# A change to a kernel

A Trainium2 kernel in Tile. Each change is traced through the code before it is run; then its result is given, and at the end why.

## The inputs

From the reference program:

~~~python
kernel_name = 'mk_decoder_postln_d1_seqx_r2_0d2d95'
~~~

The reference program's inputs, by name, type and shape:

~~~text
x: float32 [8, 512, 512]
ctx_1024: float32 [8, 512, 512]
mask_BxS2_bf1: bool [8, 512]
L0_attn_ln_w: float32 [512]
L0_attn_ln_b: float32 [512]
L0_attn_in_proj_w: float32 [512, 2048]
L0_attn_conv_w: float32 [1024, 4]
L0_attn_conv_b: float32 [1024]
L0_attn_x_proj_w: float32 [1024, 64]
L0_attn_dt_proj_w: float32 [32, 1024]
L0_attn_dt_proj_b: float32 [1024]
L0_attn_A_log: float32 [1024, 16]
L0_attn_D_param: float32 [1024]
L0_attn_out_proj_w: float32 [1024, 512]
L0_attn_res_scale: float32 [1]
L0_xattn_Wq: float32 [512, 512]
L0_xattn_bq: float32 [512]
L0_xattn_Wk: float32 [512, 512]
L0_xattn_bk: float32 [512]
L0_xattn_Wv: float32 [512, 512]
L0_xattn_bv: float32 [512]
L0_xattn_Wo: float32 [512, 512]
L0_xattn_bo: float32 [512]
L0_ffn_wg: float32 [32, 512]
L0_ffn_w1: float32 [32, 512, 512]
L0_ffn_w2: float32 [32, 512, 512]
L0_ffn_w3: float32 [32, 512, 512]
L0_ffn_sw1: float32 [512, 512]
L0_ffn_sw2: float32 [512, 512]
L0_ffn_sw3: float32 [512, 512]
~~~

## The kernel

This version passes the check below. Parts that the changes do not touch are left out, as marked.

~~~python
from contextlib import ExitStack
from itertools import chain
import concourse.bass as bass
import concourse.tile as tile
from concourse import mybir
from concourse.masks import make_identity
F32 = mybir.dt.float32
I32 = mybir.dt.int32
U8 = mybir.dt.uint8
AF = mybir.ActivationFunctionType
ALU = mybir.AluOpType
AX = mybir.AxisListType
PSUM = bass.MemoryType.PSUM
DRAM = bass.MemoryType.DRAM
P = 128
B, S, D = 8, 512, 512
DC = D // P
EPS = 1e-5
LN_EXP = "natural_log_exp_and_others"
DI = 1024
NST = 16
RANK = 32
CC = DI // P
T = 256
NT_ = T // P
NG = NST // 4
NQ = 4
QP = P // NQ
NB = 4
NPB = 3
HS = S // 2
NH = 16
HD = 32
SC = S // P
E = 32
K = 4
G = 8
EG = E // G
LG = 4
N = B * S
CAP = int(1.25 * N * K / E)
SLOTS = E * CAP
CJ = CAP // P
HALF = CAP // 2
COLS = (256, 224, HALF, 288)
ROW = D + E + 1
def layernorm(nc, pool, tiles, outs, name, wait=lambda part: part, then=None):
    n = len(tiles)
    mv = pool.tile([P, n, 2], F32, tag=f"{name}mv")
    for j, t in enumerate(tiles):
        st = pool.tile([P, 6], F32, tag=f"{name}st")
        nc.vector.bn_stats(st, t)
        nc.vector.bn_aggr(mv[:, j, :], st)
    v = pool.tile([P, n], F32, tag=f"{name}v")
    nc.vector.tensor_scalar(v, mv[:, :, 1], EPS, None, ALU.add)
    def roots():
        r = pool.tile([P, n], F32, tag=f"{name}r")
        nc.scalar.activation(r, v, AF.Ln)
        nc.scalar.activation(r, r, AF.Exp, scale=-0.5)
        def scaled():
            m = pool.tile([P, n], F32, tag=f"{name}m")
            nc.vector.tensor_tensor(m, v, r, ALU.mult)
            nc.vector.tensor_tensor(m, m, r, ALU.mult)
            nc.vector.tensor_scalar(m, m, -0.5, 1.5, ALU.mult, ALU.add)
            nc.vector.tensor_tensor(r, r, m, ALU.mult)
            less = pool.tile([P, n], F32, tag=f"{name}less")
            nc.vector.scalar_tensor_tensor(less, mv[:, :, 0], -1.0, r, ALU.mult, ALU.mult)
            for j, (t, o) in enumerate(zip(tiles, outs)):
                nc.scalar.activation(o, t, AF.Identity, bias=less[:, j : j + 1], scale=r[:, j : j + 1])
            if then:
                then()
        return wait(scaled)
    return wait(roots)
def layers(ctx, tc, a, x1d, filld, based, xbuf, arm):
    nc = tc.nc
    mp = ctx.enter_context(tc.tile_pool(name="l_mamba", bufs=1))
    bcp = ctx.enter_context(tc.tile_pool(name="l_bc", bufs=2 * NST // NG))
    cp = ctx.enter_context(tc.tile_pool(name="l_const", bufs=1))
    sm = ctx.enter_context(tc.tile_pool(name="l_small", bufs=2))
    gm = ctx.enter_context(tc.tile_pool(name="l_gate", bufs=1))
    p1 = ctx.enter_context(tc.tile_pool(name="l_p1", bufs=1))
    p2 = ctx.enter_context(tc.tile_pool(name="l_p2", bufs=2))
    p3 = ctx.enter_context(tc.tile_pool(name="l_p3", bufs=2))
    dp = ctx.enter_context(tc.tile_pool(name="l_dram", bufs=2, space=DRAM))
    psm = ctx.enter_context(tc.tile_pool(name="l_psm", bufs=2, space=PSUM))
    psy = ctx.enter_context(tc.tile_pool(name="l_psy", bufs=1, space=PSUM))
    pss = ctx.enter_context(tc.tile_pool(name="l_pss", bufs=2, space=PSUM))
    pso = ctx.enter_context(tc.tile_pool(name="l_pso", bufs=1, space=PSUM))
    ident = cp.tile([P, P], F32, name="l_ident")
    make_identity(nc, ident)
    def const(name, shape, src):
        t = cp.tile(shape, F32, name=f"l_{name}")
        nc.sync.dma_start(t, src)
        return t
    def rows(w):
        return w.rearrange("(c p) f -> p c f", p=P)
    def pieces():
# ... lines 98 to 107 left out
        for n, src in enumerate(order + [None]):
            nxt = None
            if src is not None:
                nxt = mp.tile([P, 4 * 2 * P], F32, tag="wm", name="wm", bufs=3).rearrange(
# ... lines 112 to 117 left out
    def begun(it):
        first = next(it)
        return chain([first], it)
    x0 = mp.tile([P, NT_, D], F32, tag="xt", name="xt")
# ... lines 122 to 128 left out
    w_dt = cp.tile([2 * RANK, DI], F32, name="l_w_dt")
# ... lines 130 to 135 left out
    bq = cp.tile([P, DC], F32, name="l_bq")
    bk = cp.tile([P, DC], F32, name="l_bk")
    bv = cp.tile([P, DC], F32, name="l_bv")
    wg = cp.tile([P, DC, E], F32, name="l_wg")
    aneg = cp.tile([P, CC, NQ, NG], F32, name="l_aneg")
    conv_tail = cp.tile([P, CC, 3], F32, name="l_conv_tail")
    state = cp.tile([P, CC // 2, NG, 2, NB], F32, name="l_state")
    nothing = cp.tile([P, NB, 1], F32, name="l_nothing")
    nc.gpsimd.memset(nothing, 0.0)
    das = [mp.tile([P, NB, T + 1], F32, name=f"l_da{i}") for i in range(2)]
    for da in das:
        nc.gpsimd.memset(da[:, :, 0:1], 0.0)
    ones = cp.tile([P, P], F32, name="l_ones")
    nc.gpsimd.memset(ones, 1.0)
    fold = cp.tile([P, QP], F32, name="l_fold")
# ... lines 151 to 155 left out
    before = cp.tile([P, P], F32, name="l_before")
# ... lines 157 to 159 left out
    lower = cp.tile([P, G, G], F32, name="l_lower")
# ... lines 161 to 169 left out
    masked = cp.tile([P, SC, E + K], F32, name="l_masked")
    nc.gpsimd.memset(masked[:, :, E:], -2.0)
    tops = cp.tile([P, SC, 8], F32, name="l_tops")
    first = cp.tile([P, E], F32, name="l_first")
    nc.gpsimd.iota(first, pattern=[[CAP, E]], base=-SLOTS, channel_multiplier=0, allow_small_or_imprecise_dtypes=True)
    first = first.unsqueeze(1).to_broadcast([P, SC, E])
    taken = cp.tile([P, SC + 1, E], F32, name="l_taken")
    nc.gpsimd.memset(taken, 0.0)
    qas, kas = [], []
    for i in range(NPB):
        qas.append(cp.tile([P, S], F32, name=f"l_qa{i}"))
        kas.append(cp.tile([P, S + HS], F32, name=f"l_ka{i}"))
# ... lines 182 to 184 left out
    va = cp.tile([P, SC, NH // 2, 3 * HD], F32, name="l_va")
    nc.gpsimd.memset(va[:, :, :, HD : 2 * HD], 1.0)
    def big(tag, name):
        return p1.tile([P, SC * (ROW if tag == "s1" else D)], F32, tag=tag, name=name)
    def quad(tag, name):
        return big(tag, name)[:, 0 : DC * S].rearrange("p (c t) -> p c t", c=DC)
# ... lines 191 to 193 left out
    def clear(e):
        nc.sync.dma_start(
            xbuf[e * CAP : (e + 1) * CAP, :].rearrange("(j p) d -> p j d", p=P),
            zero.unsqueeze(1).to_broadcast([P, CJ, ROW]),
        )
# ... lines 199 to 213 left out
    left, clock = [], []
    def wait(part):
        return (clock[0] + 3 if clock else 0), part
    def behind(part):
        return (clock[0] + 3 - (clock[0] + 2) % 3 if clock else 0), part
    def settle(force=False):
        due, later = [], []
        for x in left:
            (due if force or not clock or x[0] <= clock[0] else later).append(x)
        for _, part in due:
            rest = part()
            if rest:
                later.append(rest if isinstance(rest, tuple) else (0, rest))
        left[:] = later
        return due
    def dry(force=True):
        while settle(force):
            pass
    def load_x(b, t, f):
        f["xt"] = xt = mp.tile([P, NT_, D], F32, tag="xt", name="xt")
        nc.sync.dma_start(xt, a["x"][b, t * T : (t + 1) * T, :].rearrange("(j p) d -> p j d", p=P))
    def norm_x(f):
        xt = f["xt"]
        xs = [xt[:, j, :] for j in range(NT_)]
        return layernorm(nc, sm, xs, xs, "ln1", wait)
    def flip_x(q, f):
        if q == 0:
            f["xnT"], f["xs"] = mp.tile([P, DC, T], F32, tag="xnT", name="xnT"), {}
        xn, xnT = f["xt"], f["xnT"]
        ps = psm.tile([P, 2, T], F32, tag="mm", name="ps_t")
# ... lines 244 to 247 left out
        def scaled():
            for i in range(2):
                dc = 2 * q + i
                nc.scalar.activation(
                    xnT[:, dc, :], ps[:, i, :], AF.Identity, bias=lnb[:, dc : dc + 1], scale=lnw[:, dc : dc + 1]
                )
        return scaled
    def project(f, name):
        w = next(piece)
        ps = psm.tile([P, 2, T], F32, tag="mm", name=name)
# ... lines 258 to 267 left out
    def convolve(t, q, f):
        c0 = 2 * q
        ps = project(f, "ps_x")
        def first_tap():
            xp = mp.tile([P, 2, T + 3], F32, tag="xp", name="xp")
# ... lines 273 to 279 left out
            f["xs"][q] = xs = mp.tile([P, 2, T], F32, tag="xs", name="xs", bufs=5)
# ... lines 281 to 285 left out
            def other_taps():
                for i in range(2):
                    acc = xs[:, i, :]
                    for k in range(1, 4):
                        nc.vector.scalar_tensor_tensor(
                            acc, xp[:, i, k : k + T], cw[:, c0 + i, k : k + 1], acc, ALU.mult, ALU.add
                        )
            return wait(other_taps)
        return first_tap
    def gate_x(q, f):
        if q == 0:
            f["zs"] = mp.tile([P, CC, T], F32, tag="zs", name="zs")
        ps = project(f, "ps_z")
        return lambda: nc.scalar.copy(f["zs"][:, 2 * q : 2 * q + 2, :], ps) and None
    def silu(*tiles):
        for v in tiles:
            tc.keep_in_program_order(nc.scalar.activation(v, v, AF.Silu))
        tc.keep_in_program_order(nc.scalar.preload_act_table_set(LN_EXP))
    def x_proj(f):
        psd = psm.tile([P, 2, T], F32, tag="mm", name="ps_d")
        for c in range(CC):
            nc.tensor.matmul(
                psd[0:64, 0, :], w_x[:, c, :], f["xs"][c // 2][:, c % 2, :], start=(c == 0), stop=(c == CC - 1)
            )
        def spill():
            f["xd"] = xd = mp.tile([64, T], F32, tag="xd", name="xd")
            nc.scalar.copy(xd, psd[0:64, 0, :])
            f["scr"] = scr = dp.tile([2 * NST, T], F32, tag="scr", name="scr")
            nc.sync.dma_start(scr, xd[RANK : RANK + 2 * NST, :])
        return spill
    def bcast(f, g):
        got = []
        for r0 in (g, NST + g):
            t = bcp.tile([P, T], F32, tag="bc", name="bc")
            src = f["scr"].rearrange("(n s g) t -> n g s t", n=2, s=NQ)[r0 // NST, r0 % NST]
            nc.sync.dma_start(t, src.unsqueeze(0).to_broadcast([QP, NQ, T]))
            got.append(t.unsqueeze(1).to_broadcast([P, NB, T]))
        f["bc", g] = got
    def repeat(f, q, what, jj):
        f["rep", what, q, jj] = to = mp.tile([P, 2, 2, T], F32, tag="rep", name="rep", bufs=5)
        for j in range(2):
            r0 = (2 * jj + j) * QP
            src = f["ready", q][what][r0 : r0 + QP].rearrange("c i t -> c (i t)")
            nc.sync.dma_start(
                to[:, j].rearrange("p i t -> p (i t)"), src.unsqueeze(1).to_broadcast([QP, NQ, 2 * T])
            )
    def prepare(q, f):
        ps = psm.tile([P, 2, T], F32, tag="mm", name="ps_dt")
# ... lines 334 to 338 left out
        def exponentials():
            u = mp.tile([P, 2, T], F32, tag="u", name="u")
            dt = mp.tile([P, 2, T], F32, tag="dt", name="dt")
# ... lines 342 to 346 left out
            l = mp.tile([P, 2, T + 3], F32, tag="xp", name="l")[:, :, 0:T]
            nc.scalar.activation(l, u, AF.Ln, bias=1.0)
            w = dtx = mp.tile([P, 2, T], F32, tag="dtx", name="dtx")
            nc.scalar.activation(w, u, AF.Identity, bias=1.0)
            def both():
                nc.vector.scalar_tensor_tensor(w, w, -1.0, u, ALU.add, ALU.subtract)
                nc.vector.tensor_tensor(l, l, w, ALU.subtract)
                nc.vector.tensor_tensor(dt, dt, l, ALU.add)
                nc.vector.tensor_tensor(dtx, dt, f["xs"][q], ALU.mult)
                f["ready", q] = dt, dtx
                return wait(timesD)
            def timesD():
                for i in range(2):
                    c = 2 * q + i
                    nc.scalar.activation(
                        f["xs"][q][:, i, :], f["xs"][q][:, i, :], AF.Identity, scale=dpar[:, c : c + 1]
                    )
            return wait(both)
        return exponentials
    def decays(f, q, g, jj, da):
        dt = f["rep", 0, q, jj]
        for n in range(NB):
            j, i = n // 2, n % 2
            nc.scalar.activation(
                da[:, n, 1:], dt[:, j, i, :], AF.Exp, scale=aneg[:, 2 * q + i, 2 * jj + j, g : g + 1]
            )
    def carry(t, q, g, jj):
        last = state[:, q, g, jj].unsqueeze(2)
        h = mp.tile([P, NB, T + 1], F32, tag="h", name="h", bufs=6)
        nc.scalar.copy(h[:, :, 0:1], last if t else nothing)
        return h
    def steps_in(f, q, g, jj, h):
        dtx = f.pop(("rep", 1, q, jj)) if g == NG - 1 else f["rep", 1, q, jj]
        nc.vector.tensor_tensor(
            h[:, :, 1:], dtx.rearrange("p j i t -> p (j i) t"), f["bc", g][0], ALU.mult
        )
    def scan(da, h):
        flat = h.rearrange("p n t -> p (n t)")
        nc.vector.tensor_tensor_scan(flat, da.rearrange("p n t -> p (n t)"), flat, 0.0, ALU.mult, ALU.add)
    def keep(t, q, g, jj, h):
        if t < S // T - 1:
            nc.scalar.copy(state[:, q, g, jj].unsqueeze(2), h[:, :, T : T + 1])
    def collect(f, q, g, jj, h):
# ... lines 390 to 394 left out
        def products():
            if g == 0:
                f["py"] = psy.tile([P, 2, T], F32, tag="py", name="py")
                nc.tensor.matmul(f["py"], ident, xs, start=True, stop=False)
            for j in range(NQ):
                nc.tensor.matmul(
                    f["py"][j * QP : (j + 1) * QP, :, :],
                    fold,
                    hs[j // 2][:, 2 * (j % 2) : 2 * (j % 2) + 2, 0:T],
                    start=False,
                    stop=g == NG - 1,
                )
        return products
    def gated(q, f):
        f["xs"].pop(q)
        pair = f["zs"][:, 2 * q : 2 * q + 2, :]
        nc.vector.tensor_tensor(pair, pair, f["py"], ALU.mult)
    def twice_x(b, t, f):
        f["o"] = o = mp.tile([P, NT_, D], F32, tag="xt", name="o")
        nc.sync.dma_start(o, a["x"][b, t * T : (t + 1) * T, :].rearrange("(j p) d -> p j d", p=P))
        nc.scalar.mul(o, o, 2.0)
    def back(half, b, t, f):
        if half == 0:
            f["po"] = [psm.tile([P, D], F32, tag="mm", name="po") for j in range(NT_)]
# ... lines 419 to 429 left out
        def norm():
            outs = [o[:, j, :] for j in range(NT_)]
            for j in range(NT_):
                nc.vector.scalar_tensor_tensor(outs[j], pos[j], rs, outs[j], ALU.mult, ALU.add)
            r0 = b * S + t * T
            to = x1d[r0 : r0 + T, :].rearrange("(j p) d -> p j d", p=P)
            return layernorm(nc, sm, outs, outs, "ln2", wait, lambda: nc.sync.dma_start(to, o))
        return wait(norm)
    loaded = {}
    def load(name):
        loaded[name] = w = p2.tile([P, DC, D], F32, tag="wa", name="wa")
        nc.sync.dma_start(w, rows(a[name]))
    def new(shape, name):
        return gm.tile([P, SC, *shape], F32, tag=name, name=name)
    def wide(t, shape):
        return t.to_broadcast([P, SC, *shape])
    def pick(b, x2t, x2T, st):
        pl = psm.tile([P, SC, E], F32, tag="mm", name="ps_l")
        for j in range(SC):
            for dc in range(DC):
                nc.tensor.matmul(
                    pl[:, j, :], x2T[:, dc, j * P : (j + 1) * P], wg[:, dc, :], start=(dc == 0), stop=(dc == DC - 1)
                )
        return wait(lambda: choose(b, x2t, pl, st))
    def choose(b, x2t, pl, st):
        m1 = new([1], "g_m1")
# ... lines 456 to 468 left out
        both = p3.tile([P, D], F32, tag="row", name="g_eq").rearrange("p (n j g h) -> p n j g h", n=2, j=SC, g=G)
# ... lines 470 to 480 left out
        nc.vector.tensor_tensor(w4, w4, kept, ALU.add)
        return wait(lambda: best(b, x2t, sc, st)) if b < B - 1 else best(b, x2t, sc, st)
    def best(b, x2t, sc, st):
        for j in range(SC):
# ... lines 485 to 492 left out
        def weights():
            nc.vector.tensor_scalar(ws, ws, 1e-9, None, ALU.add)
            nc.vector.reciprocal(ws, ws)
            nc.vector.memset(masked[:, :, E:], -2.0)
            nc.vector.tensor_tensor(sc, sc, any_, ALU.mult)
            nc.vector.tensor_tensor(x2t[:, :, D : D + E], sc, wide(ws, [E]), ALU.mult)
            nc.gpsimd.iota(
                x2t.bitcast(I32)[:, :, D + E :], pattern=[[P, SC], [0, 1]], base=b * S, channel_multiplier=1
            )
            return wait(lambda: place(any_, st))
        if b < B - 1:
            return wait(weights)
        st["place"] = weights()[1]
    def place(any_, st):
        flat = any_.rearrange("p j e -> p (j e)")
        pbn = psm.tile([P, 2, SC * E], F32, tag="mm", name="ps_b")
        pb, pn = pbn[:, 0, :], pbn[:, 1, :]
        nc.tensor.matmul(pb, before, flat, start=True, stop=True)
        nc.tensor.matmul(pn, ones, flat, start=True, stop=True)
        return wait(lambda: locate(any_, pb, pn, st))
    def locate(any_, pb, pn, st):
        for j in range(SC):
# ... lines 515 to 527 left out
        st["dest"] = dest = gm.tile([P, SC, K], I32, tag="g_dest", name="dest")
        nc.vector.tensor_scalar(dest, tops[:, :, 0:K], -1.0, None, ALU.add)
        if not clock:
            many, more, at = (taken[:, j, :] for j in (SC, 1, 2))
            nc.vector.tensor_scalar(more, many, float(2 * COLS[1]), -1.0, ALU.is_gt, ALU.mult)
            nc.vector.tensor_scalar(at, many, float(2 * COLS[0]), 3.0, ALU.is_gt, ALU.mult)
            nc.vector.tensor_tensor(more, more, at, ALU.add)
            nc.vector.scalar_tensor_tensor(arm, many, float(2 * COLS[3]), more, ALU.is_le, ALU.add)
        if clock:
            for j in range(SC):
                send(j, st)
    def send(j, st):
        for k in range(K):
            put = nc.gpsimd.indirect_dma_start(
                out=xbuf,
                out_offset=bass.IndirectOffsetOnAxis(ap=st["dest"][:, j, k : k + 1], axis=0),
                in_=st["x2t"][:, j, :],
                in_offset=None,
                bounds_check=SLOTS - 1,
                oob_is_err=False,
            )
            tc.declare_no_dep(put.ins, group="slots", reason="other slots")
            tc.add_to_no_dep_group("slots", put.ins)
    kept = {}
    def sources(b):
        st, todo = {}, []
        def begin():
            load("Wv")
            st["cT"] = cT = quad("s2", "cT")
            nc.sync.dma_start(cT, rows(a["ctx"][b]))
            st["mk"] = mk = p1.tile([P, S], U8, tag="mk", name="mk")
            nc.sync.dma_start(mk, a["mask"][b : b + 1, :].to_broadcast([P, S]))
            kept[b] = [dp.tile([S, D], F32, tag="vd", name="vd"), dp.tile([D, S + HS], F32, tag="kd", name="kd")]
        def values(pc):
            if pc == 0:
                load("Wk")
            w, cT = loaded["Wv"], st["cT"]
            ps = dense(lambda dc: cT[:, dc, pc * P : (pc + 1) * P], lambda dc: w[:, dc, :])
            def put():
                v = p3.tile([P, D], F32, tag="row", name="v")
                nc.scalar.copy(v, ps)
                nc.sync.dma_start(kept[b][0][pc * P : (pc + 1) * P, :], v)
            return put
        def keys(oc):
            if oc == 0 and b:
                load("Wq")
            w, cT = loaded["Wk"], st["cT"]
            ps = dense(lambda dc: w[:, dc, oc * P : (oc + 1) * P], lambda dc: cT[:, dc, :])
            def put():
                k = p3.tile([P, D], F32, tag="row", name="k")
                nc.vector.scalar_tensor_tensor(k, ps, bk[:, oc : oc + 1], st["mk"], ALU.add, ALU.mult)
                nc.sync.dma_start(kept[b][1][oc * P : (oc + 1) * P, 0:S], k)
                less = p3.tile([P, D], F32, tag="row", name="less")[:, 0:HS]
                nc.vector.tensor_tensor(less, k[:, 0:HS], k[:, HS:], ALU.subtract)
                nc.sync.dma_start(kept[b][1][oc * P : (oc + 1) * P, S:], less)
            return put
        todo.append((0, begin, False))
        for j in range(SC):
            todo.append((3.4, lambda j=j: values(j), False))
        for j in range(DC):
            todo.append((3.4, lambda j=j: keys(j), False))
        return todo
    def dense(lhs, rhs, row=None):
        ps = psm.tile([P, S], F32, tag="mm", name="ps_p")
        for dc in range(DC):
            nc.tensor.matmul(ps, lhs(dc), rhs(dc), start=(dc == 0), stop=(dc == DC - 1 and row is None))
        if row is not None:
            nc.tensor.matmul(ps, ones[RANK : 2 * RANK, :], row, start=False, stop=True)
        return ps
    def units(b):
        st = {}
        todo = []
        def begin():
            if b == B - 1:
                load("Wq")
            st["x1T"] = quad("s1", "x1T")
            vd, st["kd"] = kept.pop(b)
            for pc in range(SC):
                for j in range(2):
                    nc.sync.dma_start(
                        va[:, pc, :, 2 * j * HD : (2 * j + 1) * HD],
                        vd[pc * P : (pc + 1) * P, :].rearrange("p (i j d) -> p i j d", j=2, d=HD)[:, :, j, :],
                    )
        def fetch(j):
            st["xr", j] = xr = p2.tile([P, D], F32, tag="xr", name="xr")
            nc.sync.dma_start(xr, x1d[b * S + j * P : b * S + (j + 1) * P, :])
        def flip(j):
            xr = st.pop(("xr", j))
            if j + 2 < SC:
                fetch(j + 2)
            ps = psm.tile([P, DC, P], F32, tag="mm", name="ps_tr")
            for dc in range(DC):
                nc.tensor.transpose(ps[:, dc, :], xr[:, dc * P : (dc + 1) * P], ident)
            return lambda: nc.scalar.copy(st["x1T"][:, :, j * P : (j + 1) * P], ps) and None
        def queries(oc):
            if oc == 0:
                load("Wo")
                st["qT"] = quad("s3", "qT")
            w, x1T = loaded["Wq"], st["x1T"]
            ps = dense(lambda dc: w[:, dc, oc * P : (oc + 1) * P], lambda dc: x1T[:, dc, :])
            return lambda: nc.scalar.activation(
                st["qT"][:, oc, :], ps, AF.Identity, bias=bq[:, oc : oc + 1], scale=HD**-0.5
            ) and None
        def spread(i):
            n = (b * NH // 2 + i) % NPB
            st[i] = qa, ka = qas[n], kas[n]
            for j in range(2):
                r0, r1 = (i % 2) * 2 * HD + j * HD, j * 2 * HD
                nc.sync.dma_start(qa[r1 : r1 + HD, :], st["qT"][r0 : r0 + HD, i // 2, :])
                h0 = (2 * i + j) * HD
                nc.sync.dma_start(ka[r1 : r1 + HD, :], st["kd"][h0 : h0 + HD, :])
                nc.sync.dma_start(ka[r1 + HD : r1 + HD + 1, :], filld[b : b + 1, :])
                nc.sync.dma_start(qa[r1 + HD + 1 : r1 + HD + 2, :], ka[r1 + HD + 2 : r1 + HD + 3, 0:S])
        def maximum(i, lt):
            qa, ka = st[i]
            if lt == 0:
                st["mx", i] = p2.tile([P, SC, 2], F32, tag="mx", name="mx")
            ps = pss.tile([P, 2, S], F32, tag="sc", name="ps_s")
            for j in range(2):
                r = slice(j * 2 * HD, (j + 1) * 2 * HD)
                nc.tensor.matmul(ps[:, j, :], qa[r, lt * P : (lt + 1) * P], ka[r, HS:], start=True, stop=True)
            mx = st["mx", i]
            def ramp():
                up = p2.tile([P, 2, S], F32, tag="eT", name="up")[:, :, 0:HS]
                nc.scalar.activation(up, ps[:, :, HS:], AF.Relu)
                def largest():
                    for j in range(2):
                        nc.vector.tensor_tensor_reduce(
                            up[:, j, :], ps[:, j, 0:HS], up[:, j, :], 1.0, -3e38, ALU.add, ALU.max, mx[:, lt, j : j + 1]
                        )
                return 0, largest
            return ramp
        def negate(i):
            mx = st.pop(("mx", i))
            pm = psm.tile([P, S], F32, tag="mm", name="ps_m")
            for lt in range(SC):
                nc.tensor.transpose(pm[0:2, lt * P : (lt + 1) * P], mx[:, lt, :], ident)
            def put():
                nm = p3.tile([P, D], F32, tag="row", name="nm")
                nc.scalar.mul(nm[0:2, :], pm[0:2, :], -1.0)
                for j in range(2):
                    r0 = j * 2 * HD + HD + 1
                    nc.sync.dma_start(st[i][0][r0 : r0 + 1, :], nm[j : j + 1, :])
            return put
        def weigh(i, kc):
            qa, ka = st[i]
            ps = pss.tile([P, 2, S], F32, tag="sc", name="ps_t")
            for j in range(2):
                r = slice(j * 2 * HD, (j + 1) * 2 * HD)
                nc.tensor.matmul(ps[:, j, :], ka[r, kc * P : (kc + 1) * P], qa[r, :], start=True, stop=True)
            def exponentials():
                st["eT", i, kc] = eT = p2.tile([P, 2, S], F32, tag="eT", name="eT")
                nc.scalar.activation(eT, ps, AF.Exp)
            return exponentials
        def gather(i, kc):
            if kc == 0:
                st["po"] = pso.tile([P, S], F32, tag="po", name="po")
                if i == 0:
                    st["attT"] = quad("s2", "attT")
            po, eT = st["po"], st.pop(("eT", i, kc))
            for j in range(2):
                nc.tensor.matmul(
# ... lines 690 to 697 left out
            def split():
                raw = p3.tile([P, D], F32, tag="row", name="raw")
                nc.scalar.copy(raw, po)
                if i % 2 == 0:
                    st["total"] = p1.tile([P, S], F32, tag="total", name="total")
                attT, total, oc = st["attT"], st["total"], i // 2
                for j in range(2):
                    r0, r1 = (0, HD) if j == 0 else (3 * HD, 2 * HD)
                    to = slice((i % 2) * 2 * HD + j * HD, (i % 2) * 2 * HD + (j + 1) * HD)
                    nc.sync.dma_start(attT[to, oc, :], raw[r0 : r0 + HD, :])
                    nc.sync.dma_start(total[to, :], raw[r1 : r1 + HD, :])
            return split
        def divide(oc):
            attT, total = st["attT"], st["total"]
            late = wait if oc < DC - 1 else lambda part: part
            def inverse():
                r = p3.tile([P, D], F32, tag="row", name="r")
                nc.scalar.activation(r, total, AF.Ln)
                nc.scalar.activation(r, r, AF.Exp, scale=-1.0)
                def newton():
                    nc.vector.tensor_tensor(total, total, r, ALU.mult)
                    nc.vector.scalar_tensor_tensor(total, total, -2.0, r, ALU.add, ALU.mult)
                    nc.vector.scalar_tensor_tensor(
                        attT[:, oc, :], attT[:, oc, :], -1.0, total, ALU.mult, ALU.mult
                    )
                return late(newton)
            return late(inverse)
        def output(lt):
            if lt == 0:
                st["x2t"] = big("s1", "x2t").rearrange("p (j r) -> p j r", j=SC)
                st["x2"] = [st["x2t"][:, j, 0:D] for j in range(SC)]
            xr = st.pop(("xr", lt))
            if lt + 1 < SC:
                fetch(lt + 1)
            w, attT = loaded["Wo"], st["attT"]
            pp = dense(lambda dc: attT[:, dc, lt * P : (lt + 1) * P], lambda dc: w[:, dc, :], bo)
            def add_up():
                nc.vector.tensor_tensor(st["x2"][lt], pp, xr, ALU.add)
                if lt == SC - 1:
                    return layernorm(nc, sm, st["x2"], st["x2"], "ln3")
            return add_up
        def flip2(j):
            if j == 0:
                load("sw3")
                st["x2T"] = quad("s3", "x2T")
            ps = psm.tile([P, DC, P], F32, tag="mm", name="ps_tr")
            for dc in range(DC):
                nc.tensor.transpose(ps[:, dc, :], st["x2"][j][:, dc * P : (dc + 1) * P], ident)
            return lambda: nc.scalar.copy(st["x2T"][:, :, j * P : (j + 1) * P], ps) and None
        def hidden(name, ic):
            x2T = st["x2T"]
# ... lines 749 to 752 left out
            w, hT = loaded[name], st["hT"]
            ps = dense(lambda dc: w[:, dc, ic * P : (ic + 1) * P], lambda dc: x2T[:, dc, :])
            def use():
                if name == "sw3":
                    if "silu" in st:
                        return st["silu"][0], use
                    nc.vector.tensor_tensor(hT[:, ic, :], hT[:, ic, :], ps, ALU.mult)
                    return
                nc.scalar.copy(hT[:, ic, :], ps)
                if ic == DC - 1:
                    st["silu"] = behind(lambda: st.pop("silu") and silu(hT))
                    return st["silu"]
            return use
        def shared(j):
            w, hT = loaded["sw2"], st["hT"]
            pz = dense(lambda dc: hT[:, dc, j * P : (j + 1) * P], lambda dc: w[:, dc, :])
            def out():
                z = p3.tile([P, D], F32, tag="row", name="z")
                nc.vector.tensor_tensor(z, pz, st["x2"][j], ALU.add)
                r0 = b * S + j * P
                nc.sync.dma_start(based[r0 : r0 + P, :], z)
            return out
        def add(weight, fn, *args, dry=False):
            todo.append((weight, lambda: fn(*args), dry))
        more = sources(b + 1) if b + 1 < B else []
        todo += more[:-SC]
# ... lines 779 to 781 left out
        for j in range(SC):
            todo += more[j - SC : len(more) + j - SC + 1]
            add(0.5, flip, j)
        for j in range(DC):
# ... lines 786 to 790 left out
        def max_at(m):
            if late:
                add(0.4, negate, late.pop(), dry=True)
            if m < pairs * SC:
                add(0.9, maximum, m // SC, m % SC)
                if m % SC == SC - 1:
                    late.append(m // SC)
        for m in range(ahead):
            max_at(m)
# ... lines 800 to 811 left out
        add(0, fetch, 0)
        for lt in range(SC):
            add(3.4, output, lt, dry=(lt == 0))
        for j in range(SC):
            add(0.5, flip2, j, dry=(j == 0))
        end = b == B - 1
        if end:
            add(1.5, lambda: pick(b, st["x2t"], st["x2T"], st), dry=True)
        sends = [(0, send, j, st) for j in range(SC)]
        for ic in range(DC):
            add(3.4, hidden, "sw1", ic, dry=(ic == 0))
            if ic == 0 and not end:
                add(1.5, lambda: pick(b, st["x2t"], st["x2T"], st))
        for ic in range(DC):
            add(3.4, hidden, "sw3", ic)
            if end and ic == 0:
                add(0.5, lambda: st["place"]())
            if ic == 1 and end:
                for part in sends:
                    add(*part)
# ... lines 832 to 834 left out
    def biases():
        nc.vector.tensor_scalar(bq, bq, HD**-0.5, None, ALU.mult)
        mu8 = p3.tile([P, D], F32, tag="row", name="mu8").bitcast(U8)[0:B, 0:S]
        nc.sync.dma_start(mu8, a["mask"])
        fl = p3.tile([P, D], F32, tag="row", name="fl")
# ... lines 840 to 842 left out
        less = p3.tile([P, D], F32, tag="row", name="less")[0:B, 0:HS]
        nc.vector.tensor_tensor(less, fl[0:B, 0:HS], fl[0:B, HS:], ALU.subtract)
        nc.sync.dma_start(filld[:, S:], less)
        rep = p3.tile([P, D], F32, tag="row", name="rep")
        psb = psm.tile([P, D], F32, tag="mm", name="ps_bo")
# ... lines 848 to 852 left out
        row = p3.tile([P, D], F32, tag="row", name="bo")[0:1, :]
# ... lines 854 to 858 left out
    def do(fn, *args, first=False):
        if first:
            dry(False)
        rest = fn(*args)
        settle()
        if rest:
            left.append(rest if isinstance(rest, tuple) else (0, rest))
    def finish_silu(*tiles):
        if not clock:
            dry()
        silu(*tiles)
    def work(k):
        front = 6.9 if k in (2, 3) else 3.4 if 4 <= k < 8 or k in (12, 14, 17, 20, 23) else 1.0 if k in (11, 25) else 0.0
        return 1.2 + front
# ... lines 873 to 900 left out
        after = chunks[i + 1] if i + 1 < len(chunks) else None
# ... lines 902 to 913 left out
            def part(fn, *args, first=False):
                parts.append((do, fn, *args, first))
# ... lines 916 to 946 left out
            def run(m):
                clock[0] += 1
                settle()
                for x in thirds[m]:
                    if x[0] is do:
                        do(*x[1:-1], first=x[-1])
                    else:
                        x[0](*x[1:])
# ... lines 955 to 1009 left out
def experts(ctx, tc, a, xbuf, based, arm):
    nc = tc.nc
    cp = ctx.enter_context(tc.tile_pool(name="e_const", bufs=1))
    wp = ctx.enter_context(tc.tile_pool(name="e_w", bufs=2))
    p2 = ctx.enter_context(tc.tile_pool(name="e_p2", bufs=2))
    psx = ctx.enter_context(tc.tile_pool(name="e_psx", bufs=3, space=PSUM))
    psy = ctx.enter_context(tc.tile_pool(name="e_psy", bufs=2, space=PSUM))
    pst = ctx.enter_context(tc.tile_pool(name="e_pst", bufs=2, space=PSUM))
    pso = ctx.enter_context(tc.tile_pool(name="e_pso", bufs=1, space=PSUM))
    ident = cp.tile([P, P], F32, name="e_ident")
    make_identity(nc, ident)
    FH = D // 2
    def load(e):
        got = {}
        got["x"] = xe = p2.tile([P, CJ, ROW], F32, tag="xe", name="xe", bufs=3)
        start = nc.sync.dma_start if e else nc.scalar.dma_start
        nc.sync.dma_start(xe, xbuf[e * CAP : (e + 1) * CAP, :].rearrange("(j p) d -> p j d", p=P))
        for n in ("w1", "w3", "w2"):
            got[n] = w = wp.tile([P, DC, D], F32, tag=n, name=n)
            start(w, a[n][e].rearrange("(c p) f -> p c f", p=P))
        return got
    def A(w, i, j):
        return w[:, 2 * j : 2 * j + 2, i * FH : (i + 1) * FH]
    def BW(w, j, k):
        return w[:, 2 * j : 2 * j + 2, k * FH : (k + 1) * FH]
    def B(x, j, k):
        return x[:, 2 * j : 2 * j + 2, k * HALF : (k + 1) * HALF]
    def room_w(got, n):
        s1, s2, s4 = (wp.tile([P, 2, FH], F32, tag=f"{n}s{i}", name="s", bufs=1 if n == "hT" else 2) for i in (1, 2, 4))
        got[n, "s"] = s1, s2, A(got[n], 1, 0), s4
    def sums_w(got, n):
        w = got[n]
        s1, s2, _, s4 = got[n, "s"]
        for o, x, y, op in (
            (s1, A(w, 1, 0), A(w, 1, 1), ALU.add),
            (s2, s1, A(w, 0, 0), ALU.subtract),
            (A(w, 1, 0), A(w, 0, 0), A(w, 1, 0), ALU.subtract),
            (s4, A(w, 0, 1), s2, ALU.subtract),
        ):
            nc.vector.tensor_tensor(o, x, y, op)
            yield
    def sums_w13(got):
        for n in ("w1", "w3"):
            for i, _ in enumerate(sums_w(got, n)):
                if i % 2:
                    yield
    def flip(got, j, copy=nc.vector.tensor_copy):
        ps = pst.tile([P, D], F32, tag="tr", name="ps_t")
        for dc in range(DC):
            nc.tensor.transpose(ps[:, dc * P : (dc + 1) * P], got["x"][:, j, dc * P : (dc + 1) * P], ident)
        to = got["xT"].rearrange("p c (k t) -> p c k t", k=2)[:, :, :, j * P // 2 : (j + 1) * P // 2]
        copy(to, ps.rearrange("p (c t k) -> p c k t", c=DC, k=2))
    def sums_x(got):
        x = got["xT"]
        t1, t2, t4 = (p2.tile([P, 2, HALF], F32, tag=f"t{i}", name="t") for i in (1, 2, 4))
        got["t"] = t1, t2, B(x, 0, 1), t4
        nc.vector.tensor_tensor(t1, B(x, 0, 1), B(x, 0, 0), ALU.subtract)
        nc.vector.tensor_tensor(t2, B(x, 1, 1), t1, ALU.subtract)
        nc.vector.tensor_tensor(B(x, 0, 1), B(x, 1, 1), B(x, 0, 1), ALU.subtract)
        nc.vector.tensor_tensor(t4, B(x, 1, 0), t2, ALU.subtract)
    def room_w2(got):
        got["t2"] = [wp.tile([P, 2, FH], F32, tag=f"w2t{i}", name="t", bufs=1) for i in range(4)]
    def sums_w2(got):
        w = got["w2"]
        t1, t2, t3, t4 = got["t2"]
        for o, x, y in (
            (t1, BW(w, 0, 1), BW(w, 0, 0)),
            (t2, BW(w, 1, 1), t1),
            (t3, BW(w, 1, 1), BW(w, 0, 1)),
            (t4, BW(w, 1, 0), t2),
        ):
            nc.vector.tensor_tensor(o, x, y, ALU.subtract)
            yield
    def product(ps, w, r, x, more=False):
        cols = ps.shape[-1]
        for n in range(2):
            nc.tensor.matmul(
                ps, w[:, n, r * P : (r + 1) * P], x[:, n, 0:cols], start=not more and n == 0, stop=n == 1,
                skip_group_check=more,
            )
    def hidden(got, r, side, cols):
# ... lines 1091 to 1094 left out
        def keep(ps, m, tag):
            v = p2.tile([P, HALF], F32, tag=f"{tag}{m}", name=tag)[:, 0:cols]
            nc.scalar.copy(v, ps)
            return v
        def use(m, i, k, ps, more=None):
            to = hT.rearrange("p c (t k) -> p c t k", k=2)[:, 2 * i + r, 0:cols, k]
            if more is not None:
                v = more if m else to
                nc.vector.tensor_tensor(v, ps, more, ALU.add)
            else:
                v = ps
            if m:
                nc.vector.tensor_tensor(to, to, v, ALU.mult)
            else:
                nc.scalar.activation(to, v, AF.Silu)
        p1, pu, p5 = [], [], []
        xs = [None, None]
        for m, (w, s1, s2, s3, s4) in enumerate(ws):
            xs[m] = psx.tile([P, HALF], F32, tag="h", name="ps_h")[:, 0:cols]
            product(xs[m], A(w, 0, 0), r, B(x, 0, 0))
            p1.append(keep(xs[m], m, "p1"))
        for m, (w, s1, s2, s3, s4) in enumerate(ws):
            ps = psy.tile([P, HALF], F32, tag="h2", name="ps_h")[:, 0:cols]
            product(ps, A(w, 0, 1), r, B(x, 1, 0))
            use(m, 0, 0, ps, p1[m])
        next(side, None)
        for m, (w, s1, s2, s3, s4) in enumerate(ws):
            product(xs[m], s2, r, t2, more=True)
            pu.append(keep(xs[m], m, "pu"))
        next(side, None)
        ys = []
        for m, (w, s1, s2, s3, s4) in enumerate(ws):
            ys.append(psy.tile([P, HALF], F32, tag="h2", name="ps_h")[:, 0:cols])
            product(ys[m], s1, r, t1)
            p5.append(keep(ys[m], m, "p5"))
        next(side, None)
        for m, (w, s1, s2, s3, s4) in enumerate(ws):
            product(xs[m], s3, r, t3, more=True)
            use(m, 1, 1, xs[m], p5[m])
        for m, (w, s1, s2, s3, s4) in enumerate(ws):
            product(ys[m], s4, r, B(x, 1, 1), more=True)
            use(m, 0, 1, ys[m], pu[m])
        next(side, None)
        for m, (w, s1, s2, s3, s4) in enumerate(ws):
            product(xs[m], A(w, 1, 1), r, t4, more=True)
            use(m, 1, 0, xs[m])
    def fifth(e, got, cols):
        j, y = CJ - 1, got["y"][CJ - 1]
        if 2 * cols <= j * P:
            nc.vector.memset(y, 0.0)
            return
        po = pso.tile([P, D], F32, tag="po", name="po")
        for ic in range(DC):
            nc.tensor.matmul(
                po, got["hT"][:, ic, j * P : (j + 1) * P], got["w2"][:, ic, :], start=(ic == 0), stop=(ic == DC - 1)
            )
        nc.scalar.activation(y, po, AF.Identity, scale=got["x"][:, j, D + e : D + e + 1])
    def give(e, got, side, first):
        xe, hT, w2 = got["x"], got["hT"], got["w2"]
# ... lines 1154 to 1156 left out
        def weight(j):
            return xe[:, j, D + e : D + e + 1]
        def keep(ps, r, tag, j):
            v = p2.tile([P, HALF], F32, tag=f"{tag}{r}", name=tag)[:, 0:FH]
            nc.scalar.activation(v, ps, AF.Identity, scale=weight(j))
            return v
        def use(j, k, ps, more):
            nc.vector.scalar_tensor_tensor(ys[j][:, k * FH : (k + 1) * FH], ps, weight(j), more, ALU.mult, ALU.add)
        def put(j):
            put = nc.gpsimd.indirect_dma_start(
                out=based,
                out_offset=bass.IndirectOffsetOnAxis(ap=xe.bitcast(I32)[:, j, D + E :], axis=0),
                in_=ys[j],
                in_offset=None,
                bounds_check=N - 1,
                oob_is_err=False,
                compute_op=ALU.add,
            )
            tc.declare_no_dep(put.ins, group=f"rows{e}", reason="an expert's slots hold distinct tokens")
            tc.add_to_no_dep_group(f"rows{e}", put.ins)
        s1, s2, s3, s4 = got["hT", "s"]
        next(side, None)
        xs, p1, pu, p5 = [], [], [], []
        for r in both:
            xs.append(psx.tile([P, HALF], F32, tag="h", name="ps_o")[:, 0:FH])
            product(xs[r], A(hT, 0, 0), r, BW(w2, 0, 0))
            p1.append(keep(xs[r], r, "p1", r))
        put(CJ - 1)
        next(side, None)
        for r in both:
            ps = psy.tile([P, HALF], F32, tag="h2", name="ps_o")[:, 0:FH]
# ... lines 1188 to 1193 left out
        for r in both:
            product(xs[r], s2, r, t2, more=True)
            with ExitStack() as late:
                if mybir.EngineType.Activation in first:
                    late.enter_context(tc.issue_after(first[mybir.EngineType.Activation]))
                pu.append(keep(xs[r], r, "pu", r))
        next(side, None)
        zs = []
        for r in both:
            zs.append(psy.tile([P, HALF], F32, tag="h2", name="ps_o")[:, 0:FH])
            product(zs[r], s1, r, t1)
            p5.append(keep(zs[r], r, "p5", 2 + r))
        for r in both:
            product(xs[r], s3, r, t3, more=True)
# ... lines 1208 to 1214 left out
        for r in both:
            product(xs[r], A(hT, 1, 1), r, t4, more=True)
            nc.scalar.activation(ys[2 + r][:, 0:FH], xs[r], AF.Identity, scale=weight(2 + r))
            put(2 + r)
    def between(nxt):
        for j in range(2, CJ):
            flip(nxt, j)
            if j == CJ - 1:
                sums_x(nxt)
            yield
    nxt = load(0)
    nxt["xT"] = p2.tile([P, DC, CAP], F32, tag="xT", name="xT")
# ... lines 1227 to 1247 left out
    def chosen(which, sizes, body):
        if len(sizes) == 1:
            body(sizes[0])
            return
        with tc.If(which < len(sizes) - 1) as few:
            chosen(which, sizes[:-1], body)
        with few.Else():
            body(sizes[-1])
    first = {}
    def choice(e):
        ins, (val,) = nc.values_load_multi_w_load_instructions(arm[0:1, e : e + 1])
        first.update((i.ins.engine, i.ins) for i in ins)
        return val
    which = choice(0)
    for e in range(E):
        got, nxt = nxt, load(e + 1) if e + 1 < E else None
        got["hT"] = p2.tile([P, DC, CAP], F32, tag="hT", name="hT", bufs=1)
        room_w2(got)
        room_w(got, "hT")
        got["y"] = [p2.tile([P, D], F32, tag="y", name="y", bufs=CJ + 2) for j in range(CJ)]
        if nxt:
            nxt["xT"] = p2.tile([P, DC, CAP], F32, tag="xT", name="xT")
            room_w(nxt, "w1")
            room_w(nxt, "w3")
        chosen(which, COLS, lambda cols: first_half(e, got, nxt, cols))
        if nxt:
            which = choice(e + 1)
        give(e, got, between(nxt) if nxt else iter(()), first if nxt else {})
def finish(ctx, tc, based, out):
    nc = tc.nc
    sm = ctx.enter_context(tc.tile_pool(name="c_small", bufs=4))
    pp = ctx.enter_context(tc.tile_pool(name="c_p", bufs=4))
    tc.keep_in_program_order(nc.scalar.preload_act_table_set(LN_EXP))
    last = None
    def sums(i):
        rows = slice(i * S, (i + 1) * S)
        acc = pp.tile([P, SC, D], F32, tag="acc", name="acc")
        nc.sync.dma_start(acc, based[rows, :].rearrange("(p j) d -> p j d", j=SC))
        mv = sm.tile([P, SC, 2], F32, tag="mv", name="mv")
        for j in range(SC):
            st = sm.tile([P, 6], F32, tag="st", name="st")
            nc.vector.bn_stats(st, acc[:, j, :])
            nc.vector.bn_aggr(mv[:, j, :], st)
        v = sm.tile([P, SC], F32, tag="v", name="v")
        nc.vector.tensor_scalar(v, mv[:, :, 1], EPS, None, ALU.add)
        r = sm.tile([P, SC], F32, tag="r", name="r")
        nc.scalar.activation(r, v, AF.Ln)
        nc.scalar.activation(r, r, AF.Exp, scale=-0.5)
        return rows, acc, mv, v, r
    def end(rows, acc, mv, v, r):
        m = sm.tile([P, SC], F32, tag="m", name="m")
        nc.vector.tensor_tensor(m, v, r, ALU.mult)
        nc.vector.tensor_tensor(m, m, r, ALU.mult)
        nc.vector.tensor_scalar(m, m, -0.5, 1.5, ALU.mult, ALU.add)
        nc.vector.tensor_tensor(r, r, m, ALU.mult)
        nc.vector.scalar_tensor_tensor(m, mv[:, :, 0], -1.0, r, ALU.mult, ALU.mult)
        o = pp.tile([P, SC, D], F32, tag="o", name="o")
        for j in range(SC):
            nc.scalar.activation(o[:, j, :], acc[:, j, :], AF.Identity, bias=m[:, j : j + 1], scale=r[:, j : j + 1])
        nc.scalar.dma_start(out[rows, :].rearrange("(p j) d -> p j d", j=SC), o)
    for i in range(B):
        now = sums(i)
        if last:
            end(*last)
        last = now
    end(*last)
def program(tc, a, out):
    nc = tc.nc
    with tc.tile_pool(name="dram", bufs=1, space=DRAM) as dram, tc.tile_pool(name="one", bufs=1) as one:
        x1d = dram.tile([N, D], F32, name="x1d")
        filld = dram.tile([B, S + HS], F32, name="filld")
        based = dram.tile([N, D], F32, name="based")
        xbuf = dram.tile([SLOTS, ROW], F32, name="xbuf")
        arm = one.tile([P, E], I32, name="arm")
        nc.scalar.preload_act_table_set(LN_EXP)
        with ExitStack() as ctx:
            layers(ctx, tc, a, x1d, filld, based, xbuf, arm)
        with ExitStack() as ctx:
            experts(ctx, tc, a, xbuf, based, arm)
        with ExitStack() as ctx:
            finish(ctx, tc, based, out)
def kernel(**inputs):
    import numpy as np
# ... lines 1331 to 1333 left out
    def cols(v):
        return v.reshape(-1, P).T
    layouts = {
        "ctx": lambda v: v.transpose(0, 2, 1),
        "mask": lambda v: v.view(np.uint8),
        "ln_w": cols, "ln_b": cols, "conv_b": cols, "dt_proj_b": cols, "D_param": cols, "bq": cols, "bk": cols,
        "Wq": lambda v: v.T, "Wk": lambda v: v.T, "Wv": lambda v: v.T, "Wo": lambda v: v.T, "wg": lambda v: v.T,
    }
    nc = bacc.Bacc("TRN2", target_bir_lowering=False, num_devices=1)
    arrays, args = {}, {}
    for name, v in inputs.items():
        short = names.get(name) or name.split("_", 2)[2]
        v = np.ascontiguousarray(layouts.get(short, lambda v: v)(np.asarray(v)))
        arrays[f"in_{short}"] = v
        args[short] = nc.dram_tensor(f"in_{short}", v.shape, mybir.dt.from_np(v.dtype), kind="ExternalInput").ap()
    out = nc.dram_tensor("out", (N, D), F32, kind="ExternalOutput").ap()
# ... lines 1350 to 1354 left out
~~~

## The check

Each version is built for the chip and then run in the instruction-level simulator with its race detector on. The run must end, and the outputs must be finite and agree with the reference within bounds. A version can fail by a data race, a semaphore race, a deadlock, NaN or inf, wrong values, a read of memory that it has not written, or a refusal by the build. The simulator fills memory that was never written with NaN and refuses most reads of bytes that still belong to an earlier tile. Tile gives a tile its slot at its first write; tiles of one tag take their slots in the order in which the code first writes them, while other ready work may be reordered; a deadlock over slots is found when the kernel is built.

## Change 1, to the kernel above

~~~diff
--- before.py
+++ after.py
@@ -655,7 +655,7 @@
                         nc.vector.tensor_tensor_reduce(
                             up[:, j, :], ps[:, j, 0:HS], up[:, j, :], 1.0, -3e38, ALU.add, ALU.max, mx[:, lt, j : j + 1]
                         )
-                return 0, largest
+                return (clock[0] + 1 if clock and lt < SC - 1 else 0), largest
             return ramp
         def negate(i):
             mx = st.pop(("mx", i))
@@ -1278,35 +1278,41 @@
     sm = ctx.enter_context(tc.tile_pool(name="c_small", bufs=4))
     pp = ctx.enter_context(tc.tile_pool(name="c_p", bufs=4))
     tc.keep_in_program_order(nc.scalar.preload_act_table_set(LN_EXP))
-    last = None
-    def sums(i):
-        rows = slice(i * S, (i + 1) * S)
-        acc = pp.tile([P, SC, D], F32, tag="acc", name="acc")
-        nc.sync.dma_start(acc, based[rows, :].rearrange("(p j) d -> p j d", j=SC))
-        mv = sm.tile([P, SC, 2], F32, tag="mv", name="mv")
-        for j in range(SC):
+    accs = []
+    for i in range(B):
+        acc = pp.tile([P, SC, D], F32, tag="acc", name="acc", bufs=B)
+        nc.sync.dma_start(acc, based[i * S : (i + 1) * S, :].rearrange("(p j) d -> p j d", j=SC))
+        accs.append(acc)
+    groups = [(0,), (1, 2), (3, 4), (5, 6), (7,)]
+    def sums(group):
+        n = SC * len(group)
+        mv = sm.tile([P, n, 2], F32, tag="mv", name="mv")
+        for k in range(n):
             st = sm.tile([P, 6], F32, tag="st", name="st")
-            nc.vector.bn_stats(st, acc[:, j, :])
-            nc.vector.bn_aggr(mv[:, j, :], st)
-        v = sm.tile([P, SC], F32, tag="v", name="v")
+            nc.vector.bn_stats(st, accs[group[k // SC]][:, k % SC, :])
+            nc.vector.bn_aggr(mv[:, k, :], st)
+        v = sm.tile([P, n], F32, tag="v", name="v")
         nc.vector.tensor_scalar(v, mv[:, :, 1], EPS, None, ALU.add)
-        r = sm.tile([P, SC], F32, tag="r", name="r")
+        r = sm.tile([P, n], F32, tag="r", name="r")
         nc.scalar.activation(r, v, AF.Ln)
         nc.scalar.activation(r, r, AF.Exp, scale=-0.5)
-        return rows, acc, mv, v, r
-    def end(rows, acc, mv, v, r):
-        m = sm.tile([P, SC], F32, tag="m", name="m")
+        return group, mv, v, r
+    def end(group, mv, v, r):
+        n = SC * len(group)
+        m = sm.tile([P, n], F32, tag="m", name="m")
         nc.vector.tensor_tensor(m, v, r, ALU.mult)
         nc.vector.tensor_tensor(m, m, r, ALU.mult)
         nc.vector.tensor_scalar(m, m, -0.5, 1.5, ALU.mult, ALU.add)
         nc.vector.tensor_tensor(r, r, m, ALU.mult)
         nc.vector.scalar_tensor_tensor(m, mv[:, :, 0], -1.0, r, ALU.mult, ALU.mult)
-        o = pp.tile([P, SC, D], F32, tag="o", name="o")
-        for j in range(SC):
-            nc.scalar.activation(o[:, j, :], acc[:, j, :], AF.Identity, bias=m[:, j : j + 1], scale=r[:, j : j + 1])
-        nc.scalar.dma_start(out[rows, :].rearrange("(p j) d -> p j d", j=SC), o)
-    for i in range(B):
-        now = sums(i)
+        for i, c in enumerate(group):
+            for j in range(SC):
+                t, k = accs[c][:, j, :], i * SC + j
+                nc.scalar.activation(t, t, AF.Identity, bias=m[:, k : k + 1], scale=r[:, k : k + 1])
+            nc.scalar.dma_start(out[c * S : (c + 1) * S, :].rearrange("(p j) d -> p j d", j=SC), accs[c])
+    last = None
+    for group in groups:
+        now = sums(group)
         if last:
             end(*last)
         last = now
~~~

### Trace

1. The diff, in order.
 - Hunk 1: `return 0, largest` becomes a due time of `clock[0] + 1` when `clock` is set and `lt < SC - 1` (lt 0, 1, 2). It touches the due time of the reads of `ps` (tag `sc`, PSUM, 2 slots) and `up` (tag `eT`, 2 slots), and of the write of `mx[:, lt, j]`.
 - Hunk 2a, in `finish`: eight `acc` tiles with `bufs=B`, all loaded at the start.
 - Hunk 2b: `sums` and `end` work on groups of one or two batches. `mv`, `v`, `r` and `m` get n = 4 or 8 columns.
 - Hunk 2c: tag `o` goes. The activation writes `accs[c]` in place, and the scalar queue stores it.

2. The mechanism of hunk 1. `do` calls `fn`, then `settle()`, then appends `rest`. A `ramp` appended with due 0 therefore runs at the next `settle`: the one in the next `do`, or the one after `clock[0] += 1` in `run`. If it runs at tick c, it returns (c+1, `largest`). `settle` puts that pair in `later`, and `x[0] <= clock[0]` releases it at the opening `settle` of tick c+1. For lt = 3 the due is 0, as before. With `clock` empty every due is 0, so a stretch run without a clock is unchanged.

3. Does deferral lose a `largest`? It stays in `left` until due, and `dry(True)` forces whatever is left. The closure holds `mx`, `ps` and `up`, so `st.pop(("mx", i))` in `negate` does not take the tile away. The operands and arithmetic are the old ones: the vector engine reads one tensor from PSUM (`ps`) and one from SBUF (`up`), within the one-PSUM-input rule that the Trainium skill states for VectorE. Nothing is lost or made illegal.

4. Can the two-slot tags lock? Take maxima 0, 1, 2 traced in a row, with `largest` 0 traced after the matmul of `ps` 2. That matmul needs the slot of `ps` 0, whose last reader is `largest` 0. `largest` 0 needs only `ps` 0, `up` 0 and `mx`, all obtainable before `ps` 2. Tag order constrains first writes, and `largest` first-writes only `mx`, so this ready vector work may go ahead of the stalled matmul.
 For `eT`, `up` 2 waits for `up` 0, which the same `largest` frees. When the slots alternate with `weigh`, an `eT` tile is freed by `gather`, which does not read a later `up`. `mx` has two slots, and pair i+2 needs the transposes of pair i, which do not need pair i+2. No cycle appears; the cost is a stall.

5. Is `mx` complete when `negate` reads it? `negate` transposes `mx[:, lt, :]` for lt 0 to 3. `max_at` adds it after lt = 3 with `dry=True`, which reaches `do(..., first=True)` and `dry(False)`. That call runs only parts that are due. `largest` 3 is due 0 and is drained there: `ramp` at one pass, `largest` at the next.
 `largest` 2 is different. If `ramp` 2 ran in tick c and `negate` is called in the same tick c, `largest` 2 is due c+1 and `negate` is traced first. Column 2 of `mx` would then be read unwritten.

6. By hand.
 - Separate ticks: max 2 in tick 10, another item in tick 10 runs `ramp` 2 with due 11, max 3 in tick 11. `largest` 2 runs as tick 11 opens, so `negate` in tick 11 is safe.
 - max 2 last in tick 10: `ramp` 2 runs as tick 11 opens, with due 12. max 3 and `negate` both in tick 11 would be the bad case; `negate` in tick 12 is safe.
 - All three in one tick: bad.
 Columns 0 and 1 have one or two more maxima between them and `negate`, so they need a still denser tick.

7. Does such a tick exist? The weights are 0.9 for `maximum` and 0.4 for `negate`, so max 3 with `negate` is 1.3. `behind` aligns to every third tick (4, 7, 10 and so on) and `thirds[m]` splits a step's items, so a tick is a third of a step. The code that fills `thirds` and the loop that interleaves `weigh`, `gather` and `max_at` are left out, as are `ahead` and the line that sets `late`. In an interleaved stretch, attention items between max 2 and `negate` would put several ticks between them. In the `range(ahead)` stretch the maxima stand side by side, which is the exposed place. The printed lines do not show a tick that holds the bad pattern; the risk stays open.

8. Space in `finish`. Before, `acc` and `o` had four slots each of SC·D·4 = 8192 bytes, 65536 bytes in all. Now there are eight `acc` slots, again 65536 bytes. The small tags double their columns: `mv` 64 bytes and `v`, `r`, `m` 32 bytes raw per slot. Growth is negligible.

9. Loads. Tile i of `accs` is first written by its DMA from `based[i * S : (i + 1) * S, :]`. With eight slots and eight tiles none waits for an earlier `acc`, so loading ahead of all compute cannot lock. The accumulating scatters of `experts` write `based`; `declare_no_dep` there names groups `rows{e}` for those scatters only, so the loads keep their dependencies on them.

10. Groups. (0,) has n = 4, `accs[0]`, k 0 to 3. (1, 2) has n = 8: k = 3 selects `accs[1][:, 3]`, k = 4 selects `accs[2][:, 0]`. (7,) ends at `accs[7][:, 3]`. In `end`, `k = i * SC + j` matches that order. Every batch occurs once, and `end(*last)` closes (7,). At most two groups are live, against four slots of `mv`, `v` and `r`. `st` is used up in each trip.

11. In place. `activation(t, t, ...)` overwrites `accs[c][:, j, :]` after `bn_stats` has read it, because `m` and `r` derive from those statistics. Input and output are the same access pattern, per element, on ScalarE. The store then reads `accs[c]` after four tracked writes, and no later tile reuses the slot. The view `"(p j) d -> p j d"` is the same on load and store, so rows return to their places.

12. Weighing. `finish` closes on slots, indices and tracked dependencies. The riskiest access is the `negate` read of `mx[:, 2, :]`, which would find that column unwritten if max 3 and `negate` fell in one tick with `ramp` 2. The exemption `lt < SC - 1` with `dry(False)` closes column 3, and the opening `settle` of a following tick closes column 2 when `ramp` 2 has run in an earlier tick. No printed line makes the bad tick occur, so a pass is expected, with real doubt on this read.

Verdict before the run: it passes the check (chance of passing: 60 in 100).

### Result

The version produced NaN or inf.

~~~text
NonfiniteError: ps_m_2776 has 256 nan elements, 25%
~~~

## Trying a fix

Step 5 found it: `negate` reaches `mx` before a deferred `largest`. `ps_m` is the transpose output, 2 rows by 512 columns; 256 NaN elements, 25%, are one unwritten `lt` slab, likely 2. The repair must run every pending `largest` before `negate` reads, at any tick density.

~~~diff
--- before.py
+++ after.py
@@ -656,7 +656,10 @@
                             up[:, j, :], ps[:, j, 0:HS], up[:, j, :], 1.0, -3e38, ALU.add, ALU.max, mx[:, lt, j : j + 1]
                         )
-                return (clock[0] + 1 if clock and lt < SC - 1 else 0), largest
+                st["max", i, lt] = largest
+                return (clock[0] + 1 if clock and lt < SC - 1 else 0), lambda: st.pop(("max", i, lt), lambda: None)()
             return ramp
         def negate(i):
+            for lt in range(SC):
+                st.pop(("max", i, lt), lambda: None)()
             mx = st.pop(("mx", i))
             pm = psm.tile([P, S], F32, tag="mm", name="ps_m")
~~~

Each `largest` is registered when its `ramp` runs. `dry(False)` runs all ramps, since their due time is 0, and `negate` then pops and runs what is pending, so all four slabs are written first. The entry left in `left` becomes a no-op, so nothing runs twice. No tile or byte is added. Operations move only to an earlier place in the trace. The remaining doubt is a fault in `finish` that the NaN hid, where slots and indices appear sound. Chance of passing: 87 in 100.

The patched version passed the check.

The run confirms the order of `mx` before `negate`; the patched version was not run on a chip. The patch cures the fault: each pending `largest` is traced before the transposes. It keeps the deferral and gives it up only where `negate` arrives before the due tick. That the slab is lt 2 stays unproven. The `finish` hunks took part in the passing run, but no run tested them alone.

## Why change 1 failed

`mx[:, lt, :]` is written only by `largest`, and Tile can order the read in `negate` only behind writes already traced.

Before the change, `return 0, largest` made every part due at once, so the `dry=True` drain completed all four slices. A chip would be given the same order (not run): the transpose would take whatever bytes `mx` held as the maximum used to shift the exponents. How far that harms the outputs depends on those bytes.

The trace in hindsight. Step 5 found the mechanism and step 6 the bad tick, but step 7 left it open and step 12 passed it: "No printed line makes the bad tick occur". The missing question was which line forbids that tick, and no printed one does. `for m in range(ahead): max_at(m)` puts max 2, max 3 and, if the unprinted `ahead` exceeds `SC`, then `negate` side by side, weighing 0.9 + 0.9 + 0.4 = 2.2. Single items of 3.4 are scheduled by the same list, so a tick holding all three was plausible before the run. Step 6's other bad case, max 2 last in one tick and then max 3 and `negate` in the next, needs only 0.9 + 0.4 = 1.3 in that next tick. The exact packing is left out, so which case the run met is not shown. Step 7's claim that an interleaved stretch would put several ticks between max 2 and `negate` also rests on left-out lines.

Step 3 shows only that each `largest` runs at some point, not that it runs before its reader: the forced `dry(True)` it leans on is not the drain before `negate`, which is `dry(False)`.

To carry over. When a deferred write gets a later due time, find the line that forces it before its reader is traced; a drain that runs only due parts no longer does, and an unseen packing of ticks does not close the gap.
